# A change to a kernel

A Trainium2 kernel in raw Bass. Each change is traced through the code before it is run; then its result is given, and at the end why.

## The inputs

From the reference program:

~~~python
kernel_name = 'mk_flamingo_gated_d1_seqx_r8_662c69'
~~~

The reference program's inputs, by name, type and shape:

~~~text
x: float32 [16, 128, 256]
ctx_2048: float32 [16, 128, 256]
g_xattn: float32 [1]
g_ffn: float32 [1]
L0_xattn_Wq: float32 [256, 256]
L0_xattn_bq: float32 [256]
L0_xattn_Wkv: float32 [256, 512]
L0_xattn_bkv: float32 [512]
L0_xattn_Wp: float32 [256, 256]
L0_xattn_bp: float32 [256]
L0_ffn_router_w: float32 [32, 256]
L0_ffn_expert_bias: float32 [32]
L0_ffn_gate_w: float32 [32, 128, 256]
L0_ffn_up_w: float32 [32, 128, 256]
L0_ffn_down_w: float32 [32, 256, 128]
L0_ffn_shared_gate_w: float32 [128, 256]
L0_ffn_shared_up_w: float32 [128, 256]
L0_ffn_shared_down_w: float32 [256, 128]
~~~

## The kernel

This version passes the check below. Parts that the changes do not touch are left out, as marked.

~~~python
# ... lines 1 to 3 stand in the diff
from concourse import mybir
ALU = mybir.AluOpType
ACT = mybir.ActivationFunctionType
AX = mybir.AxisListType
F32 = mybir.dt.float32
BF16 = mybir.dt.bfloat16
F16 = mybir.dt.float16
U8 = mybir.dt.uint8
U16 = mybir.dt.uint16
I32 = mybir.dt.int32
U32 = mybir.dt.uint32
P = 128
ROUND = 1.5 * 2.0 ** 23
OFFSET = 1024.0
BIG = float(2 ** 17)
# ... lines 19 to 23 left out
    def wait_ge(self, sem, value):
        if value > self.passed.get(id(sem), 0):
            self.passed[id(sem)] = value
            self.eng.wait_ge(sem, value)
class Steps:
    def __init__(self, queue, sem):
        self.queue, self.sem, self.n = queue, sem, 0
    def __call__(self, ins, between=None):
        ins.then_inc(self.sem, 1)
# ... lines 33 to 38 stand in the diff
        self.n = 0
    def upto(self, n):
        while self.n < n:
            self.n += 1
            yield
# ... lines 44 to 52 left out
    for _ in work:
        pass
def run_until(work, n):
    for _ in range(n):
        next(work)
def build(nc, io):
    T, D = io["x"].shape
    H, HD = 16, D // 16
    E, K = io["router_wT"].shape[1], 4
    I = io["experts"].shape[1] // (E + 1) // (3 * D // P)
    NT, C = T // P, D // P
    PAIRS = H // 2
# ... lines 65 to 68 left out
    LAST = NT - 1
    with ExitStack() as ctx:
        def sb(name, shape, dt=F32):
            return ctx.enter_context(nc.sbuf_tensor(name, shape, dt))
        def sem(name):
# ... lines 74 to 86 stand in the diff
        ones_sq = sb("ones_sq", [P, P], BF16)
# ... lines 88 to 94 left out
        pos_i = sb("pos_i", [P, NT, K], I32)
        score_e = sb("score_e", [P, NT, E])
# ... lines 97 to 103 stand in the diff
        banks = ctx.enter_context(nc.psum_tensor("banks", [P, 8, 512], F32))
        FIRST = 20
        ROOM, KT_WORDS, V_WORDS = FIRST * FE, PAIRS * T // 2, NT * D // 2
        R = 4
        arena = sb("arena", [P, max(ROOM + KT_WORDS + V_WORDS, (E + 1) * FE + R * P)])
        kT = arena[:, ROOM:ROOM + KT_WORDS].bitcast(BF16).rearrange("p (c t) -> p c t", c=PAIRS)
# ... lines 110 to 114 left out
        mean_all = sb("mean_all", [P, NT, 2])
# ... lines 116 to 128 stand in the diff
        k4 = room_for(2 * 2 * H * 4 * HD // 2).bitcast(BF16).rearrange("p (b m h s d) -> p b m h s d", b=2, m=2, h=H, s=4)
        quant, kfull = ([room_for(2 * D).rearrange("p (n h d) -> p n h d", n=2, h=H) for _ in range(2)] for _ in range(2))
        vs_hi = vT[0:2, 0, 0:D].bitcast(F16)
        vs_lo = vT[0:2, 1, 0:2 * D]
        cT = x2T
# ... lines 134 to 137 left out
        vpart = room_for(C * T // 512).rearrange("p (c t) -> p c t", c=C)
        vmax = room_for(C)
# ... lines 140 to 153 stand in the diff
        words = sb("words", [P, NW, CHUNKS * P], U16)
# ... lines 155 to 162 left out
        wide_bytes = words[:, :, 0:WIDE * P].bitcast(U8).rearrange("p b (t two) -> p b t two", two=2)
# ... lines 164 to 174 stand in the diff
        logit = w3
        choose = sb("choose", [P, G, E + 8])
# ... lines 177 to 197 left out
        spread = spare[:, P:2 * P]
# ... lines 199 to 205 stand in the diff
        e_t = sb("e_t", [P, 1])
        first = sb("first", [P, 1])
# ... lines 208 to 214 stand in the diff
        y_f = room5[:, 0:NT * K].rearrange("p (n k) -> p n k", n=NT)
        y_i = room5[:, NT * K:2 * NT * K].bitcast(I32)
# ... lines 217 to 219 left out
        def bank(k):
            return banks[:, k, :]
# ... lines 222 to 227 stand in the diff
        gate_mm, gate_out = sem("gate_mm"), sem("gate_out")
        stats_out, var_eps, rstd_all_out = sem("stats_out"), sem("var_eps"), sem("rstd_all_out")
        item_mm, item_read, item_whole, item_full = sem("item_mm"), sem("item_read"), sem("item_whole"), sem("item_full")
        item_hi, item_rest, item_mid, item_cut = sem("item_hi"), sem("item_rest"), sem("item_mid"), sem("item_cut")
        item_turned = [sem(f"item_turned{n}") for n in range(2)]
        v_mm, v_out, v_scale, v_biased = sem("v_mm"), sem("v_out"), sem("v_scale"), sem("v_biased")
        v_rounded, v_turned, v_int_out = sem("v_rounded"), sem("v_turned"), sem("v_int_out")
        vsum_mm, vsum_read, vsum_done = sem("vsum_mm"), sem("vsum_read"), sem("vsum_done")
        wp_scaled, words_filled = sem("wp_scaled"), sem("words_filled")
        x_normed, x_turned, xqT_out, q_mm, q_copied = sem("x_normed"), sem("x_turned"), sem("xqT_out"), sem("q_mm"), sem("q_copied")
        q_scale, q_hi, q_cut = sem("q_scale"), sem("q_hi"), sem("q_cut")
        q_turned = [sem(f"q_turned{n}") for n in range(QR)]
# ... lines 240 to 244 left out
        fillers = sem("fillers")
        heads_turned, hT_out, attn_mm = sem("heads_turned"), sem("hT_out"), sem("attn_mm")
        x_added = sem("x_added")
# ... lines 248 to 254 stand in the diff
        dve_step, pool_step = sem("dve_step"), sem("pool_step")
        expert_in = [sem(f"expert_in{n}") for n in range(2)]
# ... lines 257 to 266 left out
        vstep, pstep = Steps(dve, dve_step), Steps(pool, pool_step)
        NI = NT // 2
# ... lines 269 to 279 left out
# ... lines 280 to 294 stand in the diff
        def keys_of(kt):
# ... lines 296 to 299 left out
            return slice(start, start + 2 * P - 1, 2)
        def tiles_until(j, kind):
# ... lines 302 to 331 stand in the diff
            pe.wait_ge(ident_made, 3)
# ... lines 333 to 340 left out
            pe.wait_ge(wq_in, 48)
# ... lines 342 to 348 stand in the diff
# ... lines 349 to 357 left out
            for g in range(NT // 8):
# ... lines 359 to 365 stand in the diff
                ins.then_inc(vsum_mm, 1)
        def tensor_setup():
            query = tensor_query(0)
            run_until(query, 11)
            tensor_project_k(0)
# ... lines 371 to 382 stand in the diff
            pe.wait_ge(max_out, j - 1)
            pe.wait_ge(q_turned[t % QR], 16 * (t // QR + 1))
            score(bank(j % 2), u, m * 512).then_inc(max_mm, 1)
# ... lines 386 to 411 left out
        def tensor_after(t):
# ... lines 413 to 416 left out
            pe.wait_ge(keys_raw, sum(tiles[-1] <= t - 2 for tiles in GROUPS))
# ... lines 418 to 423 left out
            nc.tensor.matmul(half_a, hT_t[:, 0, :], wp[:, 0, :], start=True, stop=False)
# ... lines 425 to 431 stand in the diff
            for c in range(C):
                ins = nc.tensor.transpose(half_a[:, c * P:(c + 1) * P], xn[:, t % XR, c * P:(c + 1) * P], ident[:])
# ... lines 434 to 442 left out
        def tensor_route(s, g):
# ... lines 444 to 451 stand in the diff
# ... lines 452 to 566 left out
        def vector_stats():
            dve.wait_ge(x_in, 16)
            for n in range(1, NT):
                ins = nc.vector.bn_stats(stats[:, n, :], x_sb[:, n, :])
                yield
            ins.then_inc(stats_out, 1)
            yield
            dve.wait_ge(stats_out, 2)
            for n in range(1, NT):
                ins = nc.vector.bn_aggr(mean_all[:, n, :], stats[:, n, :])
                yield
            ins.then_inc(var_eps, 1)
        def vector_query(t):
            s = Slots()
# ... lines 581 to 587 stand in the diff
            dve.wait_ge(q_hi, t)
            vstep(nc.vector.tensor_reduce(q_max[:], q_sb[:], AX.X, ALU.max, apply_absolute_value=True))
            yield from s.upto(22)
            vstep(nc.vector.tensor_scalar(sq[:, t, :], q_max[:], 0.25 / 127.0, 1e-8, ALU.mult, ALU.max))
            yield from s.upto(23)
            vstep(nc.vector.reciprocal(q_rec[:], sq[:, t, :]))
            yield from s.upto(24)
            nc.vector.tensor_scalar(q_rec[:], q_rec[:], 0.25, None, ALU.mult).then_inc(q_scale, 1)
        def vector_quantise_k(n, between):
            b = n % 2
            x = quant[b]
            ps = bank(ITEM_BANK[n % 3]).rearrange("p (n h d) -> p n h d", n=2, h=H)
            dve.wait_ge(item_mm, n + 1)
            vstep(nc.vector.tensor_reduce(amax, ps, AX.X, ALU.max, apply_absolute_value=True), between)
            dve.wait_ge(item_full, n - 1)
            vstep(nc.vector.tensor_scalar(sk[:, b], amax, 1.0 / 127.0, 1e-8, ALU.mult, ALU.max), between)
            vstep(nc.vector.reciprocal(rec, sk[:, b]), between)
            dve.wait_ge(item_cut, n - 1)
            nc.vector.tensor_tensor(x, ps, rec.unsqueeze(3).broadcast_to([P, 2, H, HD]), ALU.mult).then_inc(item_read, 1)
            next(between, None)
            dve.wait_ge(item_read, n + 1)
            vstep(nc.vector.tensor_scalar(x, x, 127.0, -127.0, ALU.min, ALU.max), between)
            nc.vector.tensor_scalar(x, x, ROUND, ROUND, ALU.add, ALU.subtract).then_inc(item_whole, 1)
        def vector_scale_v():
            for n in range(C * T // 512):
                c, t = divmod(n, T // 512)
# ... lines 614 to 619 stand in the diff
            nc.vector.reciprocal(rv, sv[:]).then_inc(v_scale, 1)
        def vector_values():
            s = Slots()
            for c in range(C):
                yield from s.upto(2 * c + 1)
                dve.wait_ge(v_biased, c + 1)
                vstep(nc.vector.tensor_scalar(vT[:, c, :], vT[:, c, :], ROUND + 127.0, ROUND - 127.0, ALU.min, ALU.max))
                yield from s.upto(2 * c + 2)
                nc.vector.tensor_scalar(vTi[:, c, :], vT[:, c, :], ROUND, None, ALU.subtract).then_inc(v_rounded, 1)
            for g in range(NT // 8):
# ... lines 630 to 641 left out
                nc.vector.scalar_tensor_tensor(out=v_corr[0:2, 2 * g:2 * g + 2, :].rearrange("p n d -> p (n d)"),
                                               in0=vs_hi, scalar=ident[0:2, 0:1], in1=vs_lo,
                                               op0=ALU.mult, op1=ALU.add).then_inc(vsum_done, 1)
                dve.wait_ge(vsum_done, g + 1)
            dve.wait_ge(late_in, 48)
            for c in range(C):
# ... lines 648 to 666 stand in the diff
            dve.wait_ge(bias_out, u // 2 - MR // 2 + 1)
            nc.vector.tensor_reduce(hmax[:, u % MR, m:m + 1], bank(j % 2), AX.X, ALU.max).then_inc(max_out, 1)
        def vector_max_units(u):
            two = slice(u % MR, u % MR + 2)
            dve.wait_ge(max_out, 4 * u + 8)
            nc.vector.tensor_reduce(umax[:, two], hmax[:, two, :], AX.X, ALU.max).then_inc(max_unit, 1)
# ... lines 673 to 676 left out
        def vector_norm(t):
# ... lines 678 to 681 left out
# ... lines 682 to 687 stand in the diff
            dve.wait_ge(attn_mm, t + 1)
            dve.wait_ge(gate_out, 2)
            nc.vector.scalar_tensor_tensor(out=xt, in0=half_a, scalar=gates[:, 0:1], in1=xt,
                                           op0=ALU.mult, op1=ALU.add).then_inc(x_added, 1)
# ... lines 692 to 708 left out
        def vector_route(s, g):
            tiles = GROUPS[g]
            n, own = len(tiles), g == len(GROUPS) - 1
            rows_of = slice(tiles[0], tiles[-1] + 1)
            w_1, w_2, w_3, w_4, x, pos = (w[:, 0:n, :] for w in (w1, w2, w3, w4, logit, relu))
# ... lines 714 to 725 left out
            if own:
# ... lines 727 to 731 left out
                for k in range(13, 1, -2):
                    vstep(nc.vector.scalar_tensor_tensor(out=w_1, in0=w_1, scalar=1 / k, in1=w_4, op0=ALU.add, op1=ALU.mult))
                vstep(nc.vector.scalar_tensor_tensor(out=w_1, in0=w_1, scalar=1.0, in1=w_3, op0=ALU.add, op1=ALU.mult))
# ... lines 735 to 751 stand in the diff
            ins.then_inc(chosen_out, 1)
# ... lines 753 to 759 stand in the diff
            if own:
                dve.wait_ge(keys_raw, g + 1)
# ... lines 762 to 768 stand in the diff
            if own:
                dve.wait_ge(top_keys_out, g + 1)
                nc.vector.tensor_scalar(pos_i[:, rows_of, :], top_keys[:, rows_of, 0:K], -1.0, BIG, ALU.mult, ALU.add).then_inc(pos_out, 1)
        def vector_attention():
            beside = Beside()
            beside.start(vector_values())
# ... lines 775 to 864 left out
        def vector_experts(slot):
# ... lines 866 to 901 left out
            def tiles(start, stop, beside):
# ... lines 903 to 923 left out
        def scalar_loads():
            for n in range(4):
                keys_in = slice(n * T // 4, (n + 1) * T // 4)
# ... lines 927 to 933 stand in the diff
            act.wait_ge(item_turned[b], 32 * (n // 2))
            nc.scalar.copy(k4[:, b, :, :, 0, :], kfull[b]).then_inc(item_hi, 1)
            act.wait_ge(item_rest, n + 1)
            nc.scalar.copy(k4[:, b, :, :, 1, :], quant[b]).then_inc(item_mid, 1)
        def scalar_query(t):
            s = Slots()
# ... lines 940 to 945 stand in the diff
            act.wait_ge(q_hi, t)
            nc.scalar.copy(q_sb[:].rearrange("p h d -> p (h d)"), half_b).then_inc(q_copied, 1)
        def scalar_values():
            s = Slots()
            for g in range(NT // 4):
                yield from s.upto(8 + 3 * g)
                act.wait_ge(v_turned, g + 1)
                nc.scalar.copy(v_int[:, 4 * g:4 * g + 4, :],
                               bank(7).bitcast(BF16).rearrange("p (n d) -> p n d", n=4)).then_inc(v_int_out, 1)
        def scalar_setup():
# ... lines 956 to 969 stand in the diff
            act.wait_ge(v_scale, 1)
            act.wait_ge(v_out, C * T // 512)
            act.wait_ge(fillers, 2)
            for c in range(C):
                nc.scalar.activation(vT[:, c, :], vT[:, c, :], ACT.Identity, bias=round_c, scale=rv[:, c:c + 1]).then_inc(v_biased, 1)
        def scalar_exp(u, half):
# ... lines 976 to 984 left out
            nc.scalar.activation(out,
                                 banks[:, b0:b0 + 2, :].rearrange("p m (n o) -> p (m n) o", o=1), ACT.Exp,
                                 bias=nbias[:, u % MR:u % MR + 1], scale=sq[:, t, h:h + 1],
                                 accum_out=psums[:, t % 2, h, half:half + 1]).then_inc(exp_out, 1)
        def scalar_after(t):
# ... lines 990 to 995 stand in the diff
            nc.scalar.copy(x2T[:, :, ts], half_a.rearrange("p (c t) -> p c t", c=C)).then_inc(x2T_out, 1)
            g = last_in_group(t)
            if g is not None:
# ... lines 999 to 1001 left out
                act.wait_ge(choose_out, g)
# ... lines 1003 to 1021 left out
        def scalar_experts(slot):
# ... lines 1023 to 1041 left out
            def tiles(start, stop, slots):
# ... lines 1043 to 1048 left out
            tiles(0, EARLY, 12)
# ... lines 1050 to 1056 stand in the diff
                                    base=0, pattern=[[-1, P]], channel_multiplier=1).then_inc(ident_made, 1)
            pool.wait_ge(ident_made, 2)
            nc.gpsimd.tensor_copy(ident_b[:], ident[:]).then_inc(ident_made, 1)
            nc.gpsimd.memset(q4[:], 0.0).then_inc(zero_made, 1)
# ... lines 1061 to 1063 left out
        def gpsimd_rstd(tiles, n):
            pool.wait_ge(var_eps, n + 1)
            pool.wait_ge(fillers, 1)
            r = rstd_all[:, tiles]
            pstep(nc.gpsimd.tensor_scalar(r, mean_all[:, tiles, 1], 1e-5, None, ALU.add))
# ... lines 1069 to 1075 stand in the diff
            nc.gpsimd.memset(minus_offset[:], -OFFSET).then_inc(zero_made, 1)
# ... lines 1077 to 1080 left out
            nc.gpsimd.tensor_copy(token[:], token_i[:]).then_inc(iota_made, 1)
# ... lines 1082 to 1088 stand in the diff
            nc.gpsimd.memset(words[:, :, 0:WIDE * P], 0x6400).then_inc(words_filled, 1)
            nc.gpsimd.memset(choose[:], SENT).then_inc(fillers, 1)
            nc.gpsimd.memset(top4[:], SENT).then_inc(fillers, 1)
# ... lines 1092 to 1101 left out
        def gpsimd_query(t):
# ... lines 1103 to 1107 left out
            pstep(nc.gpsimd.tensor_scalar(q_sb[:], q_sb[:], 127.0, -127.0, ALU.min, ALU.max))
# ... lines 1109 to 1120 stand in the diff
            run_all(gpsimd_query(0))
            for n in range(1, NI):
# ... lines 1123 to 1157 left out
        def gpsimd_route(s, g):
            tiles = GROUPS[g]
            n, own = len(tiles), g == len(GROUPS) - 1
            rows_of = slice(tiles[0], tiles[-1] + 1)
            w_1, w_2, w_3, w_4, x, pos = (w[:, 0:n, :] for w in (w1, w2, w3, w4, logit, relu))
            if not own:
# ... lines 1164 to 1183 left out
                pstep(nc.gpsimd.tensor_scalar(w_1, w_1, 2.0, None, ALU.mult))
# ... lines 1185 to 1221 stand in the diff
                    out=io["slots"], out_offset=bass.IndirectOffsetOnAxis(ap=pos_i[:, t, k:k + 1].bitcast(U32), axis=0),
                    in_=token[:, t:t + 1], in_offset=None).then_inc(slots_st, 16)
# ... lines 1224 to 1268 left out
                    in_offset=bass.IndirectOffsetOnAxis(ap=y_i[:, m:m + 1].bitcast(U32), axis=0)).then_inc(yg_in[m % NG], 16)
# ... lines 1270 to 1280 stand in the diff
# ... lines 1281 to 1286 left out
            nc.sync.dma_start(io["slots"].rearrange("(p n) o -> p (n o)", p=P), spare[:, 0:E * REGION // P]).then_inc(slots_zero, 16)
        def sync_query(t):
# ... lines 1289 to 1295 stand in the diff
# ... lines 1296 to 1352 left out
def kernel(x, ctx_2048, g_xattn, g_ffn, L0_xattn_Wq, L0_xattn_bq, L0_xattn_Wkv, L0_xattn_bkv, L0_xattn_Wp,
# ... lines 1354 to 1358 left out
    D = x.shape[-1]
    bkv = n(L0_xattn_bkv)
# ... lines 1361 to 1367 left out
    arrays = {
# ... lines 1369 to 1377 stand in the diff
# ... lines 1378 to 1381 left out
    io = {k: nc.dram_tensor(f"in_{k}", a.shape, mybir.dt.from_np(a.dtype), kind="ExternalInput").ap()
          for k, a in arrays.items()}
    T = arrays["x"].shape[0]
    io["out"] = nc.dram_tensor("out_y", (T, D), F32, kind="ExternalOutput").ap()
    E, K = arrays["router_wT"].shape[1], 4
    io["slots"] = nc.dram_tensor("slots", (E * (T + 128), 1), F32, kind="Internal").ap()
    io["x_norm"] = nc.dram_tensor("x_norm", (T, D), F32, kind="Internal").ap()
    io["y_rows"] = nc.dram_tensor("y_rows", (((T * K - E) // 128 + E) * 128, D), F32, kind="Internal").ap()
# ... lines 1390 to 1392 left out
~~~

## The check

Each version is built for the chip and then run in the instruction-level simulator with its race detector on. The run must end, and the outputs must be finite and agree with the reference within bounds. A version can fail by a data race, a semaphore race, a deadlock, NaN or inf, wrong values, a read of memory that it has not written, or a refusal by the build. The simulator fills memory that was never written with NaN and refuses most reads of bytes that still belong to an earlier tile.

## Change 1, to the kernel above

~~~diff
--- before.py
+++ after.py
@@ -1,3 +1,4 @@
+import itertools
 from contextlib import ExitStack
 import numpy as np
 import concourse.bass as bass
@@ -33,6 +34,7 @@
         self.n += 1
         if between is not None:
             next(between, None)
+            next(between, None)
         self.queue.wait_ge(self.sem, self.n)
 class Slots:
     def __init__(self):
@@ -74,13 +76,12 @@
             return ctx.enter_context(nc.semaphore(name))
         x_sb = sb("x_sb", [P, NT, D])
         XR = 3
-        xh = sb("xh", [P, D])
         xn = sb("xn", [P, XR, D])
         wp = sb("wp", [P, C, D])
-        rows = sb("rows", [1, 2 * D + 2])
+        bias3 = sb("bias3", [3, 3 * D], BF16)
+        ones3 = sb("ones3", [3, P], BF16)
         bv = sb("bv", [P, C])
         wr = sb("wr", [P, C, E])
-        eb = sb("eb", [1, E])
         bias_e = sb("bias_e", [P, E])
         x2T = sb("x2T", [P, C, T])
         before = sb("before", [P, P], BF16)
@@ -97,7 +98,6 @@
         keys = sb("keys", [P, NT, E])
         top_keys = sb("top_keys", [P, NT, 8])
         share = sb("share", [P, NT, K])
-        ones = sb("ones", [1, P])
         ident = sb("ident", [P, P])
         ident_b = sb("ident_b", [P, P], BF16)
         gates = sb("gates", [P, 2])
@@ -116,13 +116,16 @@
         rstd_all = sb("rstd_all", [P, NT])
         sv = sb("sv", [P, C])
         minus_half = sb("minus_half", [P, 1])
-        plus_half = sb("plus_half", [P, 1])
         taken = [0]
         def room_for(words):
             taken[0] += words
             assert taken[0] <= ROOM
             return arena[:, taken[0] - words:taken[0]]
-        k_row = room_for(D)[0:1]
+        ones = room_for(P)[0:1]
+        eb = room_for(E)[0:1]
+        gate_row = room_for(2)[0:1]
+        rows3 = room_for(3 * D)[0:3]
+        rows_mid, rows_low = (room_for(3 * D // 2)[0:3].bitcast(BF16) for _ in range(2))
         wkv = room_for(C * 2 * D).rearrange("p (c d) -> p c d", c=C)
         vT = room_for(C * T).rearrange("p (c t) -> p c t", c=C)
         vTi = room_for(C * T // 2).bitcast(BF16).rearrange("p (c t) -> p c t", c=C)
@@ -140,14 +143,18 @@
         rv = room_for(C)
         round_c = room_for(1)
         ones_b = room_for(1).bitcast(BF16)
-        QR = 3
+        QR = 2
         wq = sb("wq", [P, C, D])
-        xqT = sb("xqT", [P, C, P])
+        hT_t = sb("hT_t", [P, C, P])
+        xqT = hT_t
         q_sb = sb("q_sb", [P, H, HD])
+        xh = q_sb[:].rearrange("p h d -> p (h d)")
         q_max = sb("q_max", [P, H])
         q_rec = sb("q_rec", [P, H])
-        q4 = sb("q4", [P, H, 4, HD], BF16)
-        qT = sb("qT", [P, QR, PAIRS, P], BF16)
+        q4 = sb("q4", [P, H * 2 * 4 * HD], BF16)
+        q_cuts = q4[:].rearrange("p (c b s d) -> p c b s d", c=PAIRS, b=4, s=4)[:, :, 0:4:3]
+        q_pairs = q_sb[:].rearrange("p (c j) d -> p c j d", j=2)
+        qT = sb("qT", [P, QR, H, P], BF16)
         NB, NW, NU, MR = 6, 3, 3, 8
         WIDE, PACKED = NT // 2, NT // 4
         CHUNKS = WIDE + PACKED
@@ -164,11 +171,10 @@
         packed_bytes = words[:, :, WIDE * P:CHUNKS * P].bitcast(U8)
         turned_bytes = pT[:, :, WIDE:CHUNKS, :].bitcast(U8).rearrange("p b c (q two) -> p b c two q", two=2)
         turned = pT[:].bitcast(U16)
-        hT_t = sb("hT_t", [P, C, P])
         stat = sb("stat", [P, 6])
         mean_var = sb("mean_var", [P, 2])
         small = sb("small", [P, 2])
-        GROUPS = [range(0, 6), range(6, 12), range(12, LAST), range(LAST, NT)]
+        GROUPS = [range(0, 5), range(5, 10), range(10, LAST - 2), range(LAST - 2, LAST), range(LAST, NT)]
         G = max(len(g) for g in GROUPS)
         relu = sb("relu", [P, G, E])
         w1, w2, w3, w4 = (sb(f"w{n}", [P, G, E]) for n in range(1, 5))
@@ -199,7 +205,7 @@
         ones_f = spare[:, 2 * P:3 * P]
         rows_i = spare[:, 3 * P:4 * P].bitcast(I32)
         count, ntile, le, tmp = (w2[:, n, :] for n in range(4))
-        ends = [w2[:, 4 + n, :] for n in range(2)]
+        ends = [w4[:, 1 + n, :] for n in range(2)]
         shift = w4[:, 0, :]
         end = ends[(E - 1).bit_length() % 2]
         tile_no = sb("tile_no", [P, 1])
@@ -208,7 +214,7 @@
         first_i = sb("first_i", [P, 1], I32)
         s1 = sb("s1", [P, 2])
         expert_i = sb("expert_i", [1, P], I32)
-        room4 = qT[:].rearrange("p r c t -> p (r c t)")
+        room4 = qT[:].rearrange("p r h t -> p (r h t)")
         pick = room4[:, 0:NT * K * E].rearrange("p (n k e) -> p n k e", n=NT, k=K)
         weight = room4[:, NT * K * E:NT * (K + 2) * E].bitcast(F32).rearrange("p (n e) -> p n e", n=NT)
         room5 = choose[:].rearrange("p n e -> p (n e)")
@@ -222,6 +228,7 @@
         post_bank = bank(2)
         half_a, half_b = post_bank[:, 0:D], post_bank[:, D:2 * D]
         x0_in, x_in, wkv_in, wq_in, late_in = sem("x0_in"), sem("x_in"), sem("wkv_in"), sem("wq_in"), sem("late_in")
+        rows_in, bias3_out = sem("rows_in"), sem("bias3_out")
         ctx_in = [sem(f"ctx_in{n}") for n in range(4)]
         ident_made, ones_made, iota_made, zero_made = sem("ident_made"), sem("ones_made"), sem("iota_made"), sem("zero_made")
         slots_zero = sem("slots_zero")
@@ -248,7 +255,7 @@
         mean_out, var2_out, rstd_out, x2_normed = sem("mean_out"), sem("var2_out"), sem("rstd_out"), sem("x2_normed")
         x2_turned, x2T_out, logit_mm, logit_out = sem("x2_turned"), sem("x2T_out"), sem("logit_mm"), sem("logit_out")
         relu_out, minus_abs, exp_small, plus_two, inverse2 = sem("relu_out"), sem("minus_abs"), sem("exp_small"), sem("plus_two"), sem("inverse2")
-        soft_out, score_out, choose_out, top_out, top4_out = sem("soft_out"), sem("score_out"), sem("choose_out"), sem("top_out"), sem("top4_out")
+        soft_out, half_bits, choose_out, top_out, top4_out = sem("soft_out"), sem("half_bits"), sem("choose_out"), sem("top_out"), sem("top4_out")
         chosen_out, mask_out, rank_mm, keys_raw = sem("chosen_out"), sem("mask_out"), sem("rank_mm"), sem("keys_raw")
         keys_out, top_keys_out, pos_out = sem("keys_out"), sem("top_keys_out"), sem("pos_out")
         x_norm_st, slots_st = [sem(f"x_norm_st{n}") for n in range(XR)], sem("slots_st")
@@ -280,15 +287,14 @@
         def query_issue(i):
             t = (i + 9) // H
             return t if (i + 9) % H == 0 and 0 < t < NT else None
-        SCATTERS = [[121 + 6 * n for n in range(6 * K)], [121 + 6 * n for n in range(6 * K)],
-                    [121 + 2 * n for n in range(3 * K)], [121 + 2 * n for n in range(K)]]
+        SCATTERS = [[121 + (6 if tiles[-1] < LAST - 1 else 2) * n for n in range(len(tiles) * K)] for tiles in GROUPS]
         def last_in_group(t):
             for g, tiles in enumerate(GROUPS):
                 if t == tiles[-1]:
                     return g
             return None
         def ranks_of(g):
-            return (post_bank if g < 2 else bank(3))[:, 0:len(GROUPS[g]) * E]
+            return (post_bank if GROUPS[g][-1] < LAST - 1 else bank(3))[:, 0:len(GROUPS[g]) * E]
         def place_in_group(t):
             return next(t - tiles[0] for tiles in GROUPS if t in tiles)
         ADD_BEHIND = 3
@@ -302,30 +308,30 @@
             return sum(k == kind for k, _ in TILES[:max(j, 0)])
         def tensor_project_k(n):
             o = bank(ITEM_BANK[n % 3])
-            pe.wait_ge(wkv_in, 32)
-            pe.wait_ge(ones_made, 1)
+            pe.wait_ge(wkv_in, 16)
+            pe.wait_ge(bias3_out, 1)
+            pe.wait_ge(ones_made, 2)
             pe.wait_ge(ctx_in[n // 2], 16)
             pe.wait_ge(item_read, n - 2)
             for m in range(2):
                 for c in range(C):
                     nc.tensor.matmul(o[:, m * D:(m + 1) * D], cT[:, c, (2 * n + m) * P:(2 * n + m + 1) * P], wkv[:, c, 0:D],
                                      start=(c == 0), stop=False)
-                ins = nc.tensor.matmul(o[:, m * D:(m + 1) * D], ones[:], k_row, start=False, stop=True)
+                ins = nc.tensor.matmul(o[:, m * D:(m + 1) * D], ones3[:], bias3[:, D:2 * D], start=False, stop=True)
             ins.then_inc(item_mm, 1)
-        def tensor_project_v():
-            for n in range(C * T // 512):
-                c, t = divmod(n, T // 512)
-                pe.wait_ge(ctx_in[t], 16)
-                pe.wait_ge(v_out, n - 1)
-                for d in range(C):
-                    ins = nc.tensor.matmul(bank(4 + n % 2), wkv[:, d, D + c * P:D + (c + 1) * P],
-                                           cT[:, d, t * 512:(t + 1) * 512], start=(d == 0), stop=(d == C - 1))
-                ins.then_inc(v_mm, 1)
+        def tensor_project_v(n):
+            c, t = divmod(n, T // 512)
+            pe.wait_ge(ctx_in[t], 16)
+            pe.wait_ge(v_out, n - 1)
+            for d in range(C):
+                ins = nc.tensor.matmul(bank(4 + n % 2), wkv[:, d, D + c * P:D + (c + 1) * P],
+                                       cT[:, d, t * 512:(t + 1) * 512], start=(d == 0), stop=(d == C - 1))
+            ins.then_inc(v_mm, 1)
         def tensor_gates():
             pe.wait_ge(late_in, 48)
             pe.wait_ge(wq_in, 48)
-            nc.tensor.matmul(bank(6)[:, 0:2], ones[:], rows[:, 2 * D:2 * D + 2], start=True, stop=True)
-            nc.tensor.matmul(bank(6)[:, 2:2 + E], ones[:], eb[:], start=True, stop=True).then_inc(gate_mm, 1)
+            nc.tensor.matmul(bank(6)[:, 0:2], ones, gate_row, start=True, stop=True)
+            nc.tensor.matmul(bank(6)[:, 2:2 + E], ones, eb, start=True, stop=True).then_inc(gate_mm, 1)
         def tensor_query(t):
             s = Slots()
             yield from s.upto(5)
@@ -342,7 +348,7 @@
             for c in range(C):
                 nc.tensor.matmul(half_b, xqT[:, c, :], wq[:, c, :], start=(c == 0), stop=False)
                 yield from s.upto(12 + c)
-            nc.tensor.matmul(half_b, ones[:], rows[:, 0:D], start=False, stop=True).then_inc(q_mm, 1)
+            nc.tensor.matmul(half_b, ones3[:], bias3[:, 0:D], start=False, stop=True).then_inc(q_mm, 1)
         def tensor_values():
             s = Slots()
             tb = bank(7).bitcast(BF16)
@@ -359,7 +365,7 @@
                 yield from s.upto(19 + 4 * g)
                 pe.wait_ge(v_int_out, NT // 4)
                 pe.wait_ge(vsum_read, g)
-                pe.wait_ge(fillers, 4)
+                pe.wait_ge(fillers, 3)
                 for n in range(4):
                     ins = nc.tensor.matmul(bank(7)[0:2, (n // 2) * D:(n // 2 + 1) * D], ones_b, v_int[:, 4 * g + n, :],
                                            start=(n % 2 == 0), stop=(n % 2 == 1))
@@ -371,12 +377,12 @@
             run_all(query)
             for n in range(1, NI):
                 tensor_project_k(n)
-            tensor_project_v()
+                tensor_project_v(n - 1)
+            tensor_project_v(NI - 1)
             tensor_gates()
         def score(out, u, k0):
             t, h = divmod(u, H)
-            half = slice((h % 2) * P // 2, (h % 2 + 1) * P // 2)
-            return nc.tensor.matmul(out, qT[half, t % QR, h // 2, :], kT[half, h // 2, k0:k0 + 512], start=True, stop=True)
+            return nc.tensor.matmul(out, qT[:, t % QR, h, :], kT[:, h // 2, k0:k0 + 512], start=True, stop=True)
         def tensor_scores_max(u, m):
             j = 4 * u + m
             t = u // H
@@ -425,7 +431,7 @@
             yield from s.upto(11)
             nc.tensor.matmul(half_a, hT_t[:, 1, :], wp[:, 1, :], start=False, stop=False)
             yield from s.upto(12)
-            nc.tensor.matmul(half_a, ones[:], rows[:, D:2 * D], start=False, stop=True).then_inc(attn_mm, 1)
+            nc.tensor.matmul(half_a, ones3[:], bias3[:, 2 * D:3 * D], start=False, stop=True).then_inc(attn_mm, 1)
             yield from s.upto(31)
             pe.wait_ge(x2_normed, t + 1)
             pe.wait_ge(q_copied, min(t + 4, NT))
@@ -444,8 +450,8 @@
             tiles = GROUPS[g]
             n = len(tiles)
             ranks = ranks_of(g)
-            yield from s.upto(111)
-            if g < 2:
+            yield from s.upto(114 if tiles[-1] < LAST - 1 else 122)
+            if tiles[-1] < LAST - 1:
                 pe.wait_ge(logit_out, tiles[-1] + 2)
             else:
                 pe.wait_ge(exp_out, 2 * U)
@@ -581,7 +587,8 @@
             dve.wait_ge(rstd_all_out, min(t, 1) + 1)
             dve.wait_ge(var_eps, min(t, 1) + 1)
             dve.wait_ge(x_turned, t)
-            nc.vector.tensor_scalar(xh[:], x_sb[:, t, :], mean_all[:, t, 0:1], rstd_all[:, t:t + 1],
+            dve.wait_ge(q_hi, t)
+            nc.vector.tensor_scalar(xh, x_sb[:, t, :], mean_all[:, t, 0:1], rstd_all[:, t:t + 1],
                                     ALU.subtract, ALU.mult).then_inc(x_normed, 1)
             yield from s.upto(21)
             dve.wait_ge(q_copied, t + 1)
@@ -614,6 +621,7 @@
                 dve.wait_ge(v_out, n + 1)
                 ins = nc.vector.tensor_reduce(vpart[:, c, t:t + 1], vT[:, c, t * 512:(t + 1) * 512], AX.X, ALU.max,
                                               apply_absolute_value=True)
+                yield
             vstep(ins)
             vstep(nc.vector.tensor_reduce(vmax, vpart, AX.X, ALU.max))
             vstep(nc.vector.tensor_scalar(sv[:], vmax, 1.0 / 127.0, 1e-8, ALU.mult, ALU.max))
@@ -648,19 +656,31 @@
                 yield from s.upto(28 + 2 * c)
                 ins = nc.vector.tensor_scalar(wp[:, c, :], wp[:, c, :], sv[:, c:c + 1], None, ALU.mult)
             ins.then_inc(wp_scaled, 1)
+        def vector_biases():
+            dve.wait_ge(rows_in, 16)
+            vstep(nc.vector.tensor_copy(bias3[:], rows3))
+            vstep(nc.vector.tensor_tensor(rows3, rows3, bias3[:], ALU.subtract))
+            vstep(nc.vector.tensor_copy(rows_mid, rows3))
+            vstep(nc.vector.tensor_tensor(rows_low, rows3, rows_mid, ALU.subtract))
+            dve.wait_ge(ident_made, 3)
+            vstep(nc.vector.tensor_scalar(bias3[:], bias3[:], ident[0:3, 0:1], None, ALU.mult))
+            vstep(nc.vector.scalar_tensor_tensor(out=bias3[:], in0=rows_mid, scalar=ident[0:3, 1:2], in1=bias3[:],
+                                                 op0=ALU.mult, op1=ALU.add))
+            nc.vector.scalar_tensor_tensor(out=bias3[:], in0=rows_low, scalar=ident[0:3, 2:3], in1=bias3[:],
+                                           op0=ALU.mult, op1=ALU.add).then_inc(bias3_out, 1)
         def vector_setup():
             dve.wait_ge(x0_in, 16)
             nc.vector.bn_stats(stats[:, 0, :], x_sb[:, 0, :]).then_inc(stats_out, 1)
             dve.wait_ge(stats_out, 1)
             nc.vector.bn_aggr(mean_all[:, 0, :], stats[:, 0, :]).then_inc(var_eps, 1)
-            query, others = vector_query(0), vector_stats()
+            query, others = vector_query(0), itertools.chain(vector_stats(), vector_scale_v())
+            vector_biases()
             run_until(query, 1)
             vector_quantise_k(0, iter(()))
             run_all(query)
             for n in range(1, NI):
-                vector_quantise_k(n, others)
+                vector_quantise_k(n, others if n > 2 else iter(()))
             run_all(others)
-            vector_scale_v()
         def vector_max(u, m):
             j = 4 * u + m
             dve.wait_ge(max_mm, j + 1)
@@ -682,6 +702,15 @@
             nc.vector.tensor_tensor(xn[:, t % XR, :].rearrange("p (h d) -> p h d", h=H),
                                     bank(7)[:, 0:D].rearrange("p (h d) -> p h d", h=H),
                                     norm[:, t % 2, :].unsqueeze(2).broadcast_to([P, H, HD]), ALU.mult).then_inc(heads_out_ok, 1)
+        def newton(alu, step, x, y, t1):
+            step(alu.tensor_tensor(t1, y, y, ALU.mult))
+            step(alu.tensor_tensor(t1, t1, x, ALU.mult))
+            yield
+            step(alu.tensor_scalar(t1, t1, -0.5, 1.5, ALU.mult, ALU.add))
+            step(alu.tensor_tensor(y, y, t1, ALU.mult))
+            yield
+        def first_root(alu, step, y):
+            step(alu.tensor_scalar(y.bitcast(I32), y.bitcast(I32), -1.0, float(0x5f3759df), ALU.mult, ALU.add))
         def vector_after(t):
             s, xt = Slots(), x_sb[:, t, :]
             yield from s.upto(16)
@@ -735,17 +764,32 @@
                 yield from s.upto(70)
                 dve.wait_ge(relu_out, g + 1)
                 nc.vector.scalar_tensor_tensor(out=w_1, in0=w_1, scalar=2.0, in1=pos, op0=ALU.mult, op1=ALU.add).then_inc(soft_out, 1)
+            yield from s.upto(74)
+            dve.wait_ge(soft_out, g + 1)
+            nc.vector.tensor_scalar(w_2.bitcast(I32), w_1.bitcast(I32), 1, None, ALU.arith_shift_right).then_inc(half_bits, 1)
+            if own:
+                dve.wait_ge(half_bits, g + 1)
+                first_root(nc.vector, vstep, w_2)
+                for _ in range(3):
+                    vstep(nc.vector.tensor_tensor(w_4, w_2, w_2, ALU.mult))
+                    vstep(nc.vector.scalar_tensor_tensor(out=w_4, in0=w_4, scalar=-0.5, in1=w_1, op0=ALU.mult, op1=ALU.mult))
+                    vstep(nc.vector.scalar_tensor_tensor(out=w_2, in0=w_4, scalar=1.5, in1=w_2, op0=ALU.add, op1=ALU.mult))
+                vstep(nc.vector.tensor_tensor(score_e[:, rows_of, :], w_2, w_1, ALU.mult))
+                dve.wait_ge(gate_out, 2)
+                dve.wait_ge(fillers, 5)
+                nc.vector.tensor_tensor(choose[:, 0:n, 0:E], score_e[:, rows_of, :],
+                                        bias_e[:].unsqueeze(1).broadcast_to([P, n, E]), ALU.add).then_inc(choose_out, 1)
             for i in range(n):
-                yield from s.upto(80 + i)
+                yield from s.upto(91 + i)
                 dve.wait_ge(choose_out, g + 1)
                 ins = nc.vector.max(top[:, i, :], choose[:, i, :])
             ins.then_inc(top_out, 1)
             if own:
                 dve.wait_ge(top_out, g + 1)
-                dve.wait_ge(fillers, 6)
+                dve.wait_ge(fillers, 5)
                 nc.vector.tensor_copy(top4[:, 0:n, 0:K], top[:, 0:n, 0:K]).then_inc(top4_out, 1)
             for i in range(n):
-                yield from s.upto(92 + i)
+                yield from s.upto(103 + i)
                 dve.wait_ge(top4_out, g + 1)
                 dve.wait_ge(mask_out, g)
                 ins = nc.vector.match_replace(chosen[:, i, :], top4[:, i, :], choose[:, i, :], SENT)
@@ -753,7 +797,7 @@
             if own:
                 dve.wait_ge(chosen_out, g + 1)
                 nc.vector.tensor_scalar(mask[:, rows_of, :], chosen[:, 0:n, 0:E], SENT, None, ALU.is_equal).then_inc(mask_out, 1)
-            yield from s.upto(115)
+            yield from s.upto(127)
             dve.wait_ge(rank_mm, g + 1)
             nc.vector.scalar_tensor_tensor(out=keys[:, rows_of, :], in0=ranks_of(g).rearrange("p (n e) -> p n e", n=n), scalar=-1.0,
                                            in1=key0[:].unsqueeze(1).broadcast_to([P, n, E]), op0=ALU.mult, op1=ALU.add).then_inc(keys_raw, 1)
@@ -762,7 +806,7 @@
                 dve.wait_ge(mask_out, g + 1)
                 nc.vector.tensor_tensor(keys[:, rows_of, :], keys[:, rows_of, :], mask[:, rows_of, :], ALU.mult).then_inc(keys_out, 1)
             for i, t in enumerate(tiles):
-                yield from s.upto(119 + i)
+                yield from s.upto(132 + i)
                 dve.wait_ge(keys_out, g + 1)
                 ins = nc.vector.max(top_keys[:, t, :], keys[:, t, :])
             ins.then_inc(top_keys_out, 1)
@@ -927,7 +971,7 @@
                 nc.scalar.dma_start(cT[:, :, keys_in], io["ctxT"].rearrange("(c p) t -> p c t", p=P)[:, :, keys_in]).then_inc(ctx_in[n], 16)
             nc.scalar.dma_start(wp[:], io["wp"].rearrange("(c p) d -> p c d", p=P)).then_inc(late_in, 16)
             nc.scalar.dma_start(wr[:], io["router_wT"].rearrange("(c p) e -> p c e", p=P)).then_inc(late_in, 16)
-            nc.scalar.dma_start(eb[:], io["expert_bias"]).then_inc(late_in, 16)
+            nc.scalar.dma_start(eb, io["expert_bias"]).then_inc(late_in, 16)
         def scalar_split_k(n):
             b = n % 2
             act.wait_ge(item_full, n + 1)
@@ -940,6 +984,7 @@
             yield from s.upto(8)
             act.wait_ge(x_turned, t + 1)
             act.wait_ge(q_mm, t)
+            act.wait_ge(attn_mm, t - 2)
             nc.scalar.copy(xqT[:].rearrange("p c t -> p (c t)"), half_b).then_inc(xqT_out, 1)
             yield from s.upto(16)
             act.wait_ge(q_mm, t + 1)
@@ -956,14 +1001,15 @@
             scalar_loads()
             query = scalar_query(0)
             run_all(query)
+            scalar_split_k(0)
             for n in range(NI):
-                scalar_split_k(n)
-            for n in range(C * T // 512):
                 c, t = divmod(n, T // 512)
                 act.wait_ge(v_mm, n + 1)
                 act.wait_ge(wq_in, 48)
                 nc.scalar.activation(vT[:, c, t * 512:(t + 1) * 512], bank(4 + n % 2), ACT.Identity,
                                      bias=bv[:, c:c + 1]).then_inc(v_out, 1)
+                if n + 1 < NI:
+                    scalar_split_k(n + 1)
             act.wait_ge(gate_mm, 1)
             nc.scalar.copy(bias_e[:], bank(6)[:, 2:2 + E]).then_inc(gate_out, 1)
             nc.scalar.activation(gates[:], bank(6)[:, 0:2], ACT.Tanh).then_inc(gate_out, 1)
@@ -990,6 +1036,7 @@
             s, ts = Slots(), slice(t * P, (t + 1) * P)
             yield from s.upto(6)
             act.wait_ge(heads_turned, t + 1)
+            act.wait_ge(q_mm, min(t + 3, NT))
             nc.scalar.copy(hT_t[:].rearrange("p c t -> p (c t)"), half_a).then_inc(hT_out, 1)
             yield from s.upto(34)
             act.wait_ge(x2_turned, t + 1)
@@ -1050,7 +1097,8 @@
             tiles(EARLY, len(TILES), 0)
         def gpsimd_constants():
             nc.gpsimd.memset(minus_half[:], -0.5).then_inc(fillers, 1)
-            nc.gpsimd.memset(ones[:], 1.0).then_inc(ones_made, 1)
+            nc.gpsimd.memset(ones, 1.0).then_inc(ones_made, 1)
+            nc.gpsimd.memset(ones3[:], 1.0).then_inc(ones_made, 1)
             nc.gpsimd.memset(ident[:], 0.0).then_inc(ident_made, 1)
             pool.wait_ge(ident_made, 1)
             nc.gpsimd.affine_select(out=ident[:], in_=ident[:], compare_op=ALU.not_equal, fill=1.0,
@@ -1069,7 +1117,6 @@
             nc.gpsimd.tensor_tensor(r, r, minus_half[:, 0:1].broadcast_to([P, tiles.stop - tiles.start]), ALU.pow).then_inc(rstd_all_out, 1)
         def gpsimd_late_constants():
             nc.gpsimd.memset(round_c, ROUND).then_inc(fillers, 1)
-            nc.gpsimd.memset(plus_half[:], 0.5).then_inc(fillers, 1)
             nc.gpsimd.memset(ones_b, 1.0).then_inc(fillers, 1)
             nc.gpsimd.memset(ones_sq[:], 1.0).then_inc(ones_made, 1)
             nc.gpsimd.memset(v_corr[:], 0.0).then_inc(zero_made, 1)
@@ -1082,7 +1129,7 @@
             nc.gpsimd.tensor_copy(region0[:], iota_i[:]).then_inc(iota_made, 1)
             nc.gpsimd.tensor_copy(lane[:], lane_i[:]).then_inc(iota_made, 1)
             pool.wait_ge(iota_made, 6)
-            pool.wait_ge(ones_made, 2)
+            pool.wait_ge(ones_made, 3)
             nc.gpsimd.tensor_scalar(key0[:], region0[:], -1.0, BIG, ALU.mult, ALU.add).then_inc(iota_made, 1)
             nc.gpsimd.affine_select(out=before[:], in_=ones_sq[:], compare_op=ALU.is_gt, fill=0.0,
                                     base=0, pattern=[[1, P]], channel_multiplier=-1).then_inc(iota_made, 1)
@@ -1109,12 +1156,12 @@
             yield from s.upto(32)
             if t > 0:
                 pool.wait_ge(q_turned[(t - 1) % QR], 16 * ((t - 1) // QR + 1))
-            nc.gpsimd.tensor_scalar(q4[:, :, 0, :], q_sb[:], ROUND, ROUND, ALU.add, ALU.subtract).then_inc(q_hi, 1)
+            nc.gpsimd.tensor_scalar(q_cuts[:, :, :, 0, :], q_pairs, ROUND, ROUND, ALU.add, ALU.subtract).then_inc(q_hi, 1)
             yield from s.upto(34)
             pool.wait_ge(q_hi, t + 1)
-            nc.gpsimd.tensor_copy(q4[:, :, 1, :], q4[:, :, 0, :]).then_inc(q_cut, 1)
+            nc.gpsimd.tensor_copy(q_cuts[:, :, :, 1, :], q_cuts[:, :, :, 0, :]).then_inc(q_cut, 1)
             yield from s.upto(36)
-            nc.gpsimd.tensor_copy(q4[:, :, 2, :], q4[:, :, 0, :]).then_inc(q_cut, 1)
+            nc.gpsimd.tensor_copy(q_cuts[:, :, :, 2, :], q_cuts[:, :, :, 0, :]).then_inc(q_cut, 1)
         def gpsimd_setup():
             gpsimd_constants()
             gpsimd_split_k(0)
@@ -1185,37 +1232,38 @@
                 yield from s.upto(70)
                 pool.wait_ge(relu_out, g + 1)
                 nc.gpsimd.tensor_tensor(w_1, w_1, pos, ALU.add).then_inc(soft_out, 1)
-            yield from s.upto(72)
-            pool.wait_ge(soft_out, g + 1)
-            pool.wait_ge(fillers, 6)
-            for i, t in enumerate(tiles):
-                yield from s.upto(72 + i)
-                ins = nc.gpsimd.tensor_tensor(score_e[:, t, :], w1[:, i, :], plus_half[:, 0:1].broadcast_to([P, E]), ALU.pow)
-            ins.then_inc(score_out, 1)
-            yield from s.upto(78)
-            pool.wait_ge(score_out, g + 1)
-            pool.wait_ge(gate_out, 2)
-            pool.wait_ge(chosen_out, g)
-            nc.gpsimd.tensor_tensor(choose[:, 0:n, 0:E], score_e[:, rows_of, :],
-                                    bias_e[:].unsqueeze(1).broadcast_to([P, n, E]), ALU.add).then_inc(choose_out, 1)
             if not own:
-                yield from s.upto(88)
+                yield from s.upto(78)
+                pool.wait_ge(half_bits, g + 1)
+                first_root(nc.gpsimd, pstep, w_2)
+                for _ in range(3):
+                    for _ in newton(nc.gpsimd, pstep, w_1, w_2, w_4):
+                        yield from s.upto(s.n + 1)
+                pstep(nc.gpsimd.tensor_tensor(score_e[:, rows_of, :], w_2, w_1, ALU.mult))
+                yield from s.upto(86)
+                pool.wait_ge(fillers, 5)
+                pool.wait_ge(gate_out, 2)
+                pool.wait_ge(chosen_out, g)
+                nc.gpsimd.tensor_tensor(choose[:, 0:n, 0:E], score_e[:, rows_of, :],
+                                        bias_e[:].unsqueeze(1).broadcast_to([P, n, E]), ALU.add).then_inc(choose_out, 1)
+            if not own:
+                yield from s.upto(99)
                 pool.wait_ge(top_out, g + 1)
                 pool.wait_ge(chosen_out, g)
                 nc.gpsimd.tensor_copy(top4[:, 0:n, 0:K], top[:, 0:n, 0:K]).then_inc(top4_out, 1)
-                yield from s.upto(102)
+                yield from s.upto(111)
                 pool.wait_ge(chosen_out, g + 1)
                 nc.gpsimd.tensor_scalar(mask[:, rows_of, :], chosen[:, 0:n, 0:E], SENT, None, ALU.is_equal).then_inc(mask_out, 1)
-                yield from s.upto(117)
+                yield from s.upto(130)
                 pool.wait_ge(keys_raw, g + 1)
                 pool.wait_ge(mask_out, g + 1)
                 nc.gpsimd.tensor_tensor(keys[:, rows_of, :], keys[:, rows_of, :], mask[:, rows_of, :], ALU.mult).then_inc(keys_out, 1)
-                yield from s.upto(120 + n)
+                yield from s.upto(134 + n)
                 pool.wait_ge(top_keys_out, g + 1)
                 nc.gpsimd.tensor_scalar(pos_i[:, rows_of, :], top_keys[:, rows_of, 0:K], -1.0, BIG, ALU.mult, ALU.add).then_inc(pos_out, 1)
             for m, at in enumerate(SCATTERS[g]):
                 t, k = tiles[m // K], m % K
-                yield from s.upto(at + n)
+                yield from s.upto(at + 14 + n)
                 pool.wait_ge(pos_out, g + 1)
                 pool.wait_ge(slots_zero, 16)
                 nc.gpsimd.indirect_dma_start(
@@ -1270,11 +1318,11 @@
         def sync_setup():
             x_rows = io["x"].rearrange("(n p) d -> p n d", p=P)
             nc.sync.dma_start(x_sb[:, 0, :], x_rows[:, 0, :]).then_inc(x0_in, 16)
+            nc.sync.dma_start(rows3, io["rows3"]).then_inc(rows_in, 16)
             nc.sync.dma_start(wkv, io["wkv"].rearrange("(c p) d -> p c d", p=P)).then_inc(wkv_in, 16)
-            nc.sync.dma_start(k_row, io["k_row"]).then_inc(wkv_in, 16)
-            nc.sync.dma_start(rows[:], io["rows"]).then_inc(wq_in, 16)
             nc.sync.dma_start(wq[:], io["wq"].rearrange("(c p) d -> p c d", p=P)).then_inc(wq_in, 16)
             nc.sync.dma_start(bv[:], io["bv"]).then_inc(wq_in, 16)
+            nc.sync.dma_start(gate_row, io["gates"]).then_inc(wq_in, 16)
             nc.sync.dma_start(x_sb[:, 1:NT, :], x_rows[:, 1:NT, :]).then_inc(x_in, 16)
             sync_query(0)
             for n in range(NI):
@@ -1289,7 +1337,7 @@
             sp.wait_ge(q_cut, 2 * t + 2)
             sp.wait_ge(exp_mm, 2 * H * (t - QR + 1))
             sp.wait_ge(max_mm, 4 * H * (t - QR + 1))
-            nc.sync.dma_start_transpose(qT[:, t % QR], q4[:].rearrange("p h s d -> p (h s d)")).then_inc(q_turned[t % QR], 16)
+            nc.sync.dma_start_transpose(qT[:, t % QR], q4[:]).then_inc(q_turned[t % QR], 16)
         def sync_weights(n):
             nc.sync.dma_start(W[:, n, :], io["experts"][:, n * FE:(n + 1) * FE]).then_inc(expert_in[n % 2], 16)
         def sync_attention():
@@ -1369,9 +1417,8 @@
         "x": n(x).reshape(-1, D),
         "ctxT": n(ctx_2048).reshape(-1, D).T,
         "wq": n(L0_xattn_Wq), "wkv": n(L0_xattn_Wkv), "wp": n(L0_xattn_Wp),
-        "k_row": bkv[None, :D],
-        "rows": np.concatenate([n(L0_xattn_bq), n(L0_xattn_bp), n(g_xattn).reshape(1),
-                                n(g_ffn).reshape(1)])[None, :],
+        "rows3": np.stack([np.concatenate([n(L0_xattn_bq), bkv[:D], n(L0_xattn_bp)])] * 3),
+        "gates": np.concatenate([n(g_xattn).reshape(1), n(g_ffn).reshape(1)])[None, :],
         "bv": bkv[D:].reshape(-1, 128).T,
         "router_wT": n(L0_ffn_router_w).T,
         "expert_bias": n(L0_ffn_expert_bias)[None, :],
~~~

### Trace

1. The hunks, in order.
 - `itertools` is imported. `Steps.__call__` advances `between` twice instead of once.
 - `xh`, `rows`, `eb`, `ones`, `k_row` and `plus_half` go. `bias3` and `ones3` (bf16, 3 partitions) come. `ones`, `eb`, `gate_row`, `rows3`, `rows_mid` and `rows_low` move into the arena.
 - `QR` goes from 3 to 2. `xqT` aliases `hT_t`, and `xh` aliases `q_sb`. `q4` and `qT` are widened with zero padding.
 - `GROUPS` becomes five groups. `ends` moves to `w4`, and `SCATTERS` and `ranks_of` are recomputed.
 - Semaphores: `rows_in` and `bias3_out` are added, and `score_out` becomes `half_bits`. Thresholds of `wkv_in`, `ones_made` and `fillers` change.
 - PE: V projections are interleaved with K projections, bias matmuls use `ones3`/`bias3`, and scores contract 128 rows.
 - DVE: `vector_biases` is added, and `vector_scale_v` becomes a generator chained behind `vector_stats`, fed from n > 2.
 - ACT: the V evacuation is interleaved with `scalar_split_k`, with waits on `attn_mm` and `q_mm`.
 - The square root becomes Newton steps on Pool, or on DVE for the last group. Slot numbers move, and the DMAs and host arrays change.

2. Sizes. `score` takes keys at `m * 512` with `j = 4 * u + m`, and `ctx_in` has four semaphores indexed by `T // 512`, so T = 2048, NT = 16 and NI = 8. `half_a, half_b` split a 512-word bank at D, and `wp` has chunks 0 and 1, so D = 256, C = 2 and HD = 16. Then `C * T // 512` = 8 = NI, so the ACT loop over NI covers exactly the eight V pieces.

3. Biases. `bias3` = bf16(r), then `rows3` = r - hi, mid = bf16 of that, and low is the rest. Multiplying by `ident[0:3, 0:1]`, `1:2` and `2:3` leaves hi in row 0, mid in row 1 and low in row 2. A ones contraction adds them. Each step waits through `vstep`. `rows_in` reaches 16 from one DMA. `ident_made` 3 comes from Pool, which waits for nothing on DVE there. PE waits `bias3_out` in `tensor_project_k(0)`, ahead of the query's bias matmul. Closed.

4. Counters. `ones_made`: ones 1, ones3 2, ones_sq 3; the waits are 2 and 3. `fillers`: minus_half 1, round_c 2, ones_b 3, choose 4, top4 5; the waits are 1, 2, 3 and 5. `wq_in`: wq, bv, gate_row = 48. `wkv_in` = 16. All match.

5. Query layout. `q4` holds 8 x 4 x 4 x 16 = 2048 elements. `0:4:3` picks b = 0 and 3. Transposed in 128-column chunks, b = 0 is rows 0 to 63 of chunk 2c, and b = 3 is rows 64 to 127 of chunk 2c+1. The other halves stay zero from `memset(q4[:], 0.0)`. Head h therefore meets its own half of `kT[:, h // 2]`. Values are right.

6. Can `xh` on `q_sb` be overwritten early? `vector_query(t)` waits `q_hi` t, which Pool raises with its last read of `q_sb` for tile t-1. ACT writes `q_sb` after `q_mm` t+1, which follows the transposes of `xh`. Closed. `hT_t` is guarded both ways by `attn_mm, t - 2` and `q_mm, min(t + 3, NT)`; the order is query(t+2), after(t), query(t+3). Whether the slots issue in that order rests partly on lines left out.

7. Setup on PE: k0, k1, v0, k2, v1, ..., k7, v6, v7. v(n) waits `v_out` n-1.
 Setup on ACT: split0, V0, split1, V1, ..., V6, split7, V7, from `if n + 1 < NI: scalar_split_k(n + 1)`. So `v_out` reaches 8 only after split7, whose first wait is `act.wait_ge(item_full, n + 1)` = 8.

8. What does item 7 need for `item_full` 8? DVE raises `item_whole` in the last line of `vector_quantise_k(7)`. Pool builds `kfull` and raises `item_full` in lines left out. `scalar_split_k` copies `kfull[b]` behind it, and the item's whole values do not exist before that last DVE instruction. The DVE wait `item_full, n - 1` guarding reuse also counts one increment per item.

9. Does DVE reach that line? Count the calls of `next` on `others` in one `vector_quantise_k`: four `vstep(..., between)` at two each make 8, and the plain `next(between, None)` makes 9. The items that receive `others` are n = 3 to 7, giving calls 1-9, 10-18, 19-27, 28-36 and 37-45.

10. `vector_stats` yields 15 times for bn_stats, once after `stats_out`, and 15 times for bn_aggr: 31. Call 32 increments `var_eps`, ends that generator, enters `vector_scale_v` at n = 0 with `dve.wait_ge(v_out, 1)`, then yields. So call 32+k waits `v_out` k+1.
 - Item 6, calls 32 to 36: `v_out` 1 to 5. V4 on ACT follows split4, which needs only item 4. This passes.
 - Item 7, call 37: `v_out` 6, V5, behind split5. Passes.
 - Item 7, call 38: `v_out` 7, V6, behind split6, whose item 6 is quantised. Passes, since PE issues v6 right after k7, and k7 needs only `item_read` 5.
 - Item 7, call 39: `v_out` 8, V7, behind split7.

11. Calls 37 and 38 come after the `amax` instruction, and call 39 after the `sk` instruction. Both precede the `tensor_tensor` that fills `x`, and so precede `item_whole` 8. DVE's queue is therefore held at `wait_ge(v_out, 8)` before the work that split7 needs. The cycle is DVE waits `v_out` 8, ACT V7 stands behind split7, split7 waits `item_full` 8, Pool waits for item 7 whole, and that instruction stands behind the DVE wait. Could an earlier wait have cached 8 in `passed`? No earlier DVE line waits for `v_out` 8. The one dependency not printed is Pool's wait, and `kfull` for item 7 cannot be formed without it.

12. Would the old single advance have avoided it? It gives 5 calls per item, 25 over five items, short of call 32; `run_all(others)` would then meet the waits after item 7. The doubled `next` is what brings call 39 inside item 7.

13. Remaining places, briefly. Groups of at most 5 fit `w2` rows 0-3 and `w4` rows 0-2. Pool's Newton steps are two-input SBUF operations separated by `pstep`. SBUF growth is about balanced by the removed tiles. Reuse of the arena's `ones` under the expert weights depends on omitted waits, and it comes later than setup.

14. The cycle lies in setup, on every schedule, before any output is made. The forecast is a hang there, with DVE, ACT and Pool waiting on each other at K item 7.

Verdict before the run: it deadlocks (chance of passing: 5 in 100).

### Result

The version deadlocked.

~~~text
DeadlockException: Deadlock detected!
simulate(): machine quiescent with 22 timeline(s) still parked — deadlock:
  core 0 I-1256: parked on SemWait { wait: SyncWait { sync_type: semaphore, id: 124, ant_name: Some("item_full"), wait_mode: sem_ge_imm, wait_value: Some(8), wait_reg: None }, receive_overhead_ns: 4 }
  core 0 I-20548: parked on SemWait { wait: SyncWait { sync_type: semaphore, id: 132, ant_name: Some("v_out"), wait_mode: sem_ge_imm, wait_value: Some(8), wait_reg: None }, receive_overhead_ns: 7 }
  core 0 I-3834: parked on SemWait { wait: SyncWait { sync_type: semaphore, id: 123, ant_name: Some("item_whole"), wait_mode: sem_ge_imm, wait_value: Some(8), wait_reg: None }, receive_overhead_ns: 35 }
[cut]
~~~

## Trying a fix

Step 11 found this fault: `item_full` at 8 is ACT's wait in `scalar_split_k(7)`, `v_out` at 8 is DVE's at call 39, and `item_whole` at 8 is likely Pool's; the list is cut. Item 7 must take no `others`, since its final `v_out` wait needs item 7 whole.

~~~diff
--- before.py
+++ after.py
@@ -680,5 +680,5 @@
             run_all(query)
             for n in range(1, NI):
-                vector_quantise_k(n, others if n > 2 else iter(()))
+                vector_quantise_k(n, others if 2 < n < NI - 1 else iter(()))
             run_all(others)
         def vector_max(u, m):
~~~

Items 3 to 6 now give 36 calls, so the last wait inside an item is `v_out` 5, which needs only K item 4. Waits 6 to 8 fall to `run_all(others)`, after `item_whole` 8 is issued, so split7 and V7 can finish. No count or space changes. The risk is a later fault that the hang hid: routing slots of the five groups, or arena reuse, both resting partly on left-out lines. Chance of passing: 77 in 100.

The patched version failed with a semaphore race.

~~~text
SemaphoreRace: DVE (I-23712) increments semaphore 201:pos_out from 4 to 5 and is not ordered after Pool (I-6039)'s wait for it >= 4, which can be met by Pool (I-6036) (incremented it to 4) and also by this update: on hardware the wait may pass after either.
~~~

### A second try, on top of the first

The deadlock is gone; a semaphore race that it hid now shows. Pool (I-6036) raises `pos_out` to 4 for g = 3, and Pool (I-6039) waits for 4 before that group's scatters. DVE (I-23712) is the own group, g = 4, whose `pos_i` instruction raises it to 5. DVE waits `top_keys_out` there, which only DVE raises, so nothing orders its increment behind Pool's fourth or behind Pool's wait. The change moved the own group's `choose_out` from Pool to DVE; likely Pool's queue gave that order before. The repair must order increment 5 after the counted four, so DVE waits `pos_out` g first. `top4_out` and `keys_out` also change hands, but group 3's DVE lines wait for 4, and `mask_out` g is waited for before own `chosen`.

~~~diff
--- before.py
+++ after.py
@@ -813,4 +813,5 @@
             if own:
                 dve.wait_ge(top_keys_out, g + 1)
+                dve.wait_ge(pos_out, g)
                 nc.vector.tensor_scalar(pos_i[:, rows_of, :], top_keys[:, rows_of, 0:K], -1.0, BIG, ALU.mult, ALU.add).then_inc(pos_out, 1)
         def vector_attention():
~~~

DVE's increment to 5 now follows all four that Pool's wait counts, so that wait cannot pass early. The new risk is a cycle: Pool's `pos_out` 4 needs `top_keys_out` 4, which DVE has already issued, because the own group waits for 5. Pool's own-group scatters should stand behind it in the queue, though that interleaving rests on left-out lines. Another race later in the expert phase could still appear. Chance of passing: 80 in 100.

The patched version passed the check.

The passing run bears out both edits together; the `pos_out` line was not run alone, nor was the patched version run on a chip. The patch cures both faults. It gives up item 7's overlap with `others`, and the last `pos_i` stands behind Pool. "Item 7 must take no `others`" is too strong: by step 10 calls 37 and 38 pass. "The repair must order increment 5 after the counted four" is too strong as well: ordering it after Pool's wait for 4 would also be safe. Pool's old ordering and queue order were guessed from left-out lines.

## Why change 1 failed

For the deadlock the deciding rule is from the code: an instruction queued behind an unsatisfied wait cannot supply what that wait needs. Before the change `vector_scale_v()` ran after the last K item, and ACT made all its splits before the first V copy. A chip would hang too: the Trainium skill's page on debugging hangs names an unsatisfiable set of semaphore waits as a cause.

The second fault has its own rule. An increment that a wait for at least a count did not count is safe when it is ordered after the wait, or after the increments that the wait counted. The last group's increment was ordered after neither. Once DVE waits for the four counted increments, the second condition holds.

The trace in hindsight. The forecast of a deadlock was right. Step 11 decided it, resting on the counts in steps 7, 9 and 10: nine advances per item, 31 yields, and advance 39 carrying `v_out` 8 all recount correctly. The trace missed the second fault: step 4 matched counts and thresholds for some semaphores, but asked of none whether a later increment from another queue could satisfy a wait. The square root's move to DVE for the last group, listed in step 1, called for that question at `pos_out`.

One side remark is false: step 13 calls Pool's Newton steps two-input operations, but in `newton` the line `step(alu.tensor_scalar(t1, t1, -0.5, 1.5, ALU.mult, ALU.add))` takes one tensor input; nothing in the forecast rests on it. Step 8 inferred Pool's part in `item_full` from lines left out; the parked wait on `item_whole` 8 supports it. Step 6's slot order and step 13's arena reuse also rested on left-out lines; the patched version's pass met no fault there under the simulator. Step 12's single-advance case, 25 advances against 32, recounts correctly but was not run.

To carry over. When waits are moved into a generator that is advanced inside another routine, count the advances and find which instruction each wait lands before; then check that the engine meant to satisfy it does not itself need that later instruction. When work moves to another engine, also check, for each semaphore which both engines raise, that an increment which a wait did not count is still ordered after that wait or after the increments that it counted.
